# A change to a kernel

A Trainium2 kernel in raw Bass. Each change is traced through the code before it is run; then its result is given, and at the end why.

## The inputs

From the reference program:

~~~python
kernel_name = 'mk_flamingo_gated_d1_seqx_r4_ed6da2'
~~~

The reference program's inputs, by name, type and shape:

~~~text
x: float32 [8, 512, 512]
ctx_2048: float32 [8, 1601, 512]
g_xattn: float32 [1]
g_ffn: float32 [1]
L0_xattn_wq: float32 [512, 512]
L0_xattn_bq: float32 [512]
L0_xattn_wkv: float32 [1024, 512]
L0_xattn_bkv: float32 [1024]
L0_xattn_wp: float32 [512, 512]
L0_xattn_bp: float32 [512]
L0_ffn_gate_w: float32 [32, 512]
L0_ffn_gate_bias: float32 [32]
L0_ffn_w1: float32 [32, 512, 256]
L0_ffn_w2: float32 [32, 256, 512]
L0_ffn_w3: float32 [32, 512, 256]
L0_ffn_shared_gate: float32 [512, 512]
L0_ffn_shared_up: float32 [512, 512]
L0_ffn_shared_down: float32 [512, 512]
~~~

## The kernel

This version passes the check below. Parts that the changes do not touch are left out, as marked.

~~~python
from contextlib import ExitStack
import concourse.bass as bass
from concourse import mybir
FP32, FP16, BF16, I32, U32 = (mybir.dt.float32, mybir.dt.float16, mybir.dt.bfloat16,
                              mybir.dt.int32, mybir.dt.uint32)
ALU = mybir.AluOpType
ACT = mybir.ActivationFunctionType
X_AXIS = mybir.AxisListType.X
B, N, D = 8, 512, 512
M = 1601
HEADS, DH = 16, 32
P = 128
TT = N // P
DC = D // P
KT = (M + P - 1) // P
GROUPS, GH = 4, 4
PIECES = 4
PIECE = [M // PIECES + (1 if i < M % PIECES else 0) for i in range(PIECES)]
PIECE_AT = [sum(PIECE[:i]) for i in range(PIECES)]
E, TOPK, EGROUPS, EPG, CAP, F, FS = 32, 4, 4, 8, 128, 256, 512
TOK = B * N
FSC, FC = FS // P, F // P
KSPLIT = 3 * DH
SCALE = 1.0 / float(DH) ** 0.5
EPS = 1e-5
ROUND = 12582912.0
CT_SLOTS = 3
V_EARLY = min(6, (KT - 1) // 2)
V_LATE = 4
VAR_AT = 5
UN = 4
DMA = 16
def rows(t):
    return min(P, M - t * P)
def prep_tiles(g, step=None):
    score_max = [("max", g, j, qt, i) for j in range(GH) for qt in range(TT) for i in range(PIECES)]
    at = [[] for _ in range(KT)]
    at[0] = [("q", g)] + [("k", g, i) for i in range(PIECES // 2)]
    at[1] = [("k", g, i) for i in range(PIECES // 2, PIECES)]
    first, last = 3, KT - 2
    per = -(-len(score_max) // (last - first))
    for s in range(first, last):
        at[s] = score_max[(s - first) * per:(s - first + 1) * per]
    at[last] = [("maxT", g)]
    return at[step] if step is not None else [t for s in at for t in s]
def first_keys():
    return [key for key in prep_tiles(0) if key[0] == "k"]
def first_queries():
    left = [("v", t) for t in range(V_EARLY, KT - V_LATE)]
    return prep_tiles(0)[0:1] + left + [key for key in prep_tiles(0)[1:] if key[0] != "k"]
def values_after(t):
    return t // 2 - 1 if t % 2 == 0 and 0 <= t // 2 - 1 < V_EARLY else None
def setup_order():
    return ([("wqT", c) for c in range(DC)] + [("wpT", c) for c in range(DC)]
            + [("wkT", c) for c in range(DC)] + [("wvT", c) for c in range(DC)]
            + [("gateT",), ("swp",)])
def batch_order():
    order = []
    for t in range(KT):
        order.append(("ctxT", t))
        if values_after(t) is not None:
            order.append(("v", values_after(t)))
    order += first_keys()
    order += [("xT", c) for c in range(DC)] + [("sx",)]
    order += first_queries()
    for g in range(GROUPS):
        for kt in range(KT):
            if g + 1 < GROUPS:
                order += prep_tiles(g + 1, kt)
            if kt == 1 and g:
                order += [("oT", g - 1), ("sumT", g - 1)]
    order += [("oT", GROUPS - 1), ("sumT", GROUPS - 1)]
    order += [("oiT", c) for c in range(DC)] + [("y", t) for t in range(TT)]
    order += [("hT", c) for c in range(DC)] + [("logits",)]
    for f in range(FSC):
        order += [("gate", f), ("up", f)]
    order += [("cum",), ("total",)]
    order += [("down", t) for t in range(TT)]
    if len(order) % 2:
        order.append(("even",))
    return order
def expert_order():
    order = [("hgT", 0)]
    for u in range(UN):
        order += [("eg", u), ("eu", u)] + ([("hgT", u + 1)] if u + 1 < UN else []) + [("ey", u)]
    return order
class Ring:
    def __init__(self):
        self.n, self.base, self.per, at = {}, {}, {}, 0
        for stage, order, times in (("setup", setup_order(), 1), ("batch", batch_order(), B),
                                    ("expert", expert_order(), E // UN)):
            assert len(order) % 2 == 0 and len(set(order)) == len(order)
            for i, key in enumerate(order):
                self.n[(stage,) + key] = i
            self.base[stage], self.per[stage] = at // 2, len(order) // 2
            at += len(order) * times
    def bank(self, *key):
        return self.n[key] % 2
    def done(self, it, *key):
        stage = key[0]
        k = self.base[stage] + self.n[key] // 2 + 1
        return k if stage == "setup" else it * self.per[stage] + k
class Steps:
    def __init__(self, engine, sem, wait_carrier=None):
        self.engine, self.sem, self.wait_carrier = engine, sem, wait_carrier
        self.base, self.k, self.it, self.per = 0, 0, None, 0
    def mark(self, instruction):
        self.k += 1
        instruction.then_inc(self.sem, 1)
    def value(self):
        return self.base + self.k if self.it is None else self.it * self.per + (self.base + self.k)
    def settle(self):
        self.engine.wait_ge(self.sem, self.value())
    def carry_wait(self):
        self.engine.sem_inc(self.wait_carrier, 1)
    def enter(self, it, per):
        self.base, self.k, self.it, self.per = self.base + self.k, 0, it, per
    def leave(self, times):
        assert self.k <= self.per, (self.k, self.per)
        self.settle()
        if self.k < self.per:
            self.engine.sem_inc(self.sem, self.per - self.k)
        self.base, self.k, self.it = self.base + self.per * times, 0, None
def build(nc, x, ctx_in, g_xattn, g_ffn, wq, bq, wkv, bkv, wp, bp, gate_w, gate_bias, w1, w2, w3,
          shared_gate, shared_up, shared_down, out):
    x_v = x.rearrange("b (t p) d -> b p t d", p=P)
    out_v = out[0:TOK, :].rearrange("(b t p) d -> b p t d", p=P, t=TT)
    h_scr = nc.dram_tensor("h_rows", [TOK + CAP, D], FP32).ap()
    h_v = h_scr[0:TOK, :].rearrange("(b t p) d -> b p t d", p=P, t=TT)
    slot_scr = nc.dram_tensor("slot_rows", [E * CAP, 2], FP32).ap()
    slot_v = slot_scr.rearrange("(e c) w -> e c w", c=CAP)
    w1_v = w1.rearrange("e (c p) f -> e p c f", p=P)
    w3_v = w3.rearrange("e (c p) f -> e p c f", p=P)
    w2_v = w2.rearrange("e (c p) d -> e p c d", p=P)
    max_scr = nc.dram_tensor("max_rows", [2, GH * TT, P], FP16).ap()
    ring = Ring()
    ctx = ExitStack()
    with ctx:
        def sb(name, shape, dt):
            return ctx.enter_context(nc.sbuf_tensor(name, shape, dt))
        def sem(name):
            return ctx.enter_context(nc.semaphore(name))
        ident = sb("ident", [P, P], FP32)
        identb = sb("identb", [P, P], BF16)
        tri = sb("tri", [P, P], BF16)
        onesb = sb("onesb", [P, P], BF16)
        ones = sb("ones", [P, DH], FP32)
        lane = sb("lane", [P, E], FP32)
        eps = sb("eps", [P, 1], FP32)
        wqT = sb("wqT", [P, DC, D], BF16)
        wpT = sb("wpT", [P, DC, D], BF16)
        wkv_hi = sb("wkv_hi", [P, 2, DC, D], FP16)
        wkv_lo = sb("wkv_lo", [P, 2, DC, D], FP16)
        sg = sb("sg", [P, DC, FS], FP32)
        su = sb("su", [P, DC, FS], FP32)
        sd = sb("sd", [P, FSC, D], FP32)
        gateT = sb("gateT", [P, DC, E], FP32)
        gbias = sb("gbias", [P, E], FP32)
        swq = sb("swq", [P, 4], FP32)
        swp = sb("swp", [P, 4], FP32)
        swp_row = sb("swp_row", [P, D], FP32)
        bp_row = sb("bp_row", [P, D], FP32)
        bv_row = sb("bv_row", [P, D], FP32)
        bq_col = sb("bq_col", [P, 4], FP32)
        bk_col = sb("bk_col", [P, 4], FP32)
        tanhs = sb("tanhs", [P, 2], FP32)
        xin = sb("xin", [P, TT, D], FP32)
        work = sb("work", [P, TT, D], FP32)
        q_int = sb("q_int", [P, TT, D], BF16)
        qT_int = sb("qT_int", [P, DC, N], BF16)
        stats = sb("stats", [P, TT, 6], FP32)
        mv = sb("mv", [P, TT, 2], FP32)
        std = sb("std", [P, TT], FP32)
        rstd = sb("rstd", [P, TT], FP32)
        amax = sb("amax", [P, TT], FP32)
        sx = sb("sx", [P, TT], FP32)
        inv = sb("inv", [P, TT], FP32)
        so = sb("so", [P, TT], FP32)
        sx_row = sb("sx_row", [P, N], FP32)
        ctx_raw = sb("ctx_raw", [P, CT_SLOTS, D], FP32)
        ctx_hi_flat = sb("ctx_hi", [P, DC * M], FP16)
        ctx_hi = ctx_hi_flat[:, :].rearrange("p (c m) -> p c m", c=DC)
        ctx_lo_flat = sb("ctx_lo", [P, DC * M], FP16)
        ctx_lo = ctx_lo_flat[:, :].rearrange("p (c m) -> p c m", c=DC)
        v_sb = sb("v_sb", [P, KT, D], FP32)
        qf = sb("qf", [P, N], FP32)
        zero_rows = qf
        q_hi = sb("q_hi", [P, N], FP16)
        q_lo = sb("q_lo", [P, N], FP16)
        k_hi = sb("k_hi", [P, M], FP16)
        k_lo = sb("k_lo", [P, M], FP16)
        k_stack = sb("k_stack", [KSPLIT + 1, 2, GH, M], FP16)
        q_stack = sb("q_stack", [KSPLIT + 1, 2, GH, N], FP16)
        piece_max = sb("piece_max", [P, GH * TT, PIECES], FP32)
        row_max = sb("row_max", [P, GH * TT], FP32)
        max_row = sb("max_row", [GH * TT, P], FP16)
        probs = sb("probs", [P, 2, GH, N], FP32)
        oT_sb = sb("oT_sb", [P, N], FP32)
        sum_sb = sb("sum_sb", [P, N], FP32)
        gate_raw = sum_sb[0:E, :]
        rsum = sb("rsum", [P, TT, GH], FP32)
        hT, actT = probs[:, 0], probs[:, 1]
        sig, gsil = oT_sb, sum_sb
        onehot = v_sb[:, 8, :].rearrange("p (t k e) -> p t k e", t=TT, k=TOPK)
        picked = v_sb[:, 9, :].rearrange("p (t k e) -> p t k e", t=TT, k=TOPK)
        scores, biased, masked, cum = (v_sb[:, 10, i * TT * E:(i + 1) * TT * E].rearrange("p (t e) -> p t e", t=TT)
                                       for i in range(4))
        top8 = v_sb[:, 11, 0:TT * E].rearrange("p (t q e) -> p t q e", t=TT, q=EGROUPS)
        gsum = sb("gsum", [P, TT, 8], FP32)
        gtop = sb("gtop", [P, TT, 8], FP32)
        gidx = sb("gidx", [P, TT, 8], U32)
        gidxf = sb("gidxf", [P, TT, 2], FP32)
        geq = sb("geq", [P, TT, 2, EGROUPS], FP32)
        gmask = sb("gmask", [P, TT, EGROUPS], FP32)
        etop = sb("etop", [P, TT, 8], FP32)
        eidx = sb("eidx", [P, TT, 8], U32)
        eidxf = sb("eidxf", [P, TT, TOPK], FP32)
        chosen = sb("chosen", [P, TT, E], BF16)
        carry = sb("carry", [P, E], FP32)
        pos = sb("pos", [P, TT, TOPK], FP32)
        over = sb("over", [P, TT, TOPK], FP32)
        slotf = sb("slotf", [P, TT, TOPK], FP32)
        slot = sb("slot", [P, TT, TOPK], I32)
        wk = sb("wk", [P, TT, TOPK], FP32)
        wsum = sb("wsum", [P, TT], FP32)
        wrec = sb("wrec", [P, TT], FP32)
        payload = sb("payload", [P, TT, TOPK, 2], FP32)
        slot_init = sb("slot_init", [P, E, 2], FP32)
        payload_i = payload[:, :, :, :].bitcast(I32)
        token = sb("token", [P, TT, TOPK], FP32)
        def part(buf, first, count, pattern, **sizes):
            return buf[:, first:first + count, :].rearrange(pattern, **sizes)
# ... lines 233 to 245 left out
        s_ps = [ctx.enter_context(nc.psum_tensor(f"s_ps{j}", [P, 512], FP32)) for j in range(GH)]
        r_ps = [ctx.enter_context(nc.psum_tensor(f"r_ps{i}", [P, 512], FP32)) for i in range(2)]
        o_ps = ctx.enter_context(nc.psum_tensor("o_ps", [P, 512], FP32))
        sum_ps = ctx.enter_context(nc.psum_tensor("sum_ps", [P, 512], FP32))
# ... lines 250 to 309 left out
        def full(eng, it, *key):
            k = ring.bank(*key)
            eng.wait_ge(bank_full[k], ring.done(it, *key))
            return r_ps[k]
        def free_of(*key):
            return bank_free[ring.bank(*key)]
# ... lines 316 to 354 left out
                def stack_queries(g, r):
                    sp.wait_ge(q_split, b * GROUPS + g + 1)
                    for j in range(GH):
                        src = slice(j * DH, (j + 1) * DH)
                        for k, part in enumerate((q_hi, q_hi, q_lo)):
                            sp.dma_start(q_stack[k * DH:(k + 1) * DH, r, j, :], part[src, :]).then_inc(stack_in, DMA)
                def stack_keys(g, r):
                    sp.wait_ge(k_split, b * GROUPS + g + 1)
                    for j in range(GH):
                        src = slice(j * DH, (j + 1) * DH)
                        for k, part in enumerate((k_hi, k_lo, k_hi)):
                            sp.dma_start(k_stack[k * DH:(k + 1) * DH, r, j, :], part[src, :]).then_inc(stack_in, DMA)
# ... lines 367 to 395 left out
            def open_tile(it, *key):
                k = ring.bank(*key)
                pe.wait_ge(bank_free[k], ring.done(it, *key))
                return r_ps[k]
            def close(last, *key):
                last.then_inc(bank_full[ring.bank(*key)], 1)
# ... lines 402 to 428 left out
                def int_transposes(name):
                    for c in range(DC):
                        ps = open_tile(b, "batch", name, c)[:, :].bitcast(BF16)
                        for t in range(TT):
                            last = nc.tensor.transpose(ps[:, t * P:(t + 1) * P], q_int[:, t, c * P:(c + 1) * P], identb[:, :])
                        close(last, "batch", name, c)
                def values(t):
                    pe.wait_ge(ctx_lo_ready, b * KT + t + 1)
                    w = rows(t)
                    ps = open_tile(b, "batch", "v", t)
                    n = 0
                    for a, wt in ((ctx_hi, wkv_hi), (ctx_lo, wkv_hi), (ctx_hi, wkv_lo)):
                        for c in range(DC):
                            last = nc.tensor.matmul(ps[0:w, :], a[:, c, t * P:t * P + w], wt[:, 1, c, :],
                                                    start=(n == 0), stop=(n == 3 * DC - 1))
                            n += 1
                    close(last, "batch", "v", t)
                def late_value(i, n):
                    t = KT - V_LATE + i
                    a, wt = ((ctx_hi, wkv_hi), (ctx_lo, wkv_hi), (ctx_hi, wkv_lo))[n // DC]
                    w, c = rows(t), n % DC
                    last = nc.tensor.matmul(s_ps[i][0:w, :], a[:, c, t * P:t * P + w], wt[:, 1, c, :],
                                            start=(n == 0), stop=(n == 3 * DC - 1))
                    if n == 3 * DC - 1:
                        last.then_inc(late_v_ready, 1)
# ... lines 454 to 483 left out
                def scores_of(g, kt, j):
                    w = rows(kt)
                    if kt == 0 and j == 0:
                        pe.wait_ge(max_in, b * GROUPS * DMA + (g + 1) * DMA)
                    pe.wait_ge(probs_ready, b * GROUPS * KT * GH + (g * KT + kt) * GH + j + 1)
                    nc.tensor.matmul(s_ps[j][0:w, :], k_stack[:, g % 2, j, kt * P:kt * P + w],
                                     q_stack[:, g % 2, j, :], start=True, stop=True).then_inc(scores_ready, 1)
# ... lines 491 to 504 left out
                def heads_out(g):
                    pe.wait_ge(heads_copied, b * GROUPS + g + 2)
                    ps = open_tile(b, "batch", "oT", g)
                    for t in range(TT):
                        last = nc.tensor.transpose(ps[:, t * P:(t + 1) * P], oT_sb[:, t * P:(t + 1) * P], ident[:, :])
                    close(last, "batch", "oT", g)
                    ps = open_tile(b, "batch", "sumT", g)
                    for t in range(TT):
                        last = nc.tensor.matmul(ps[:, t * GH:(t + 1) * GH], sum_sb[:, t * P:(t + 1) * P],
                                                ident[:, ::DH], start=True, stop=True)
                    close(last, "batch", "sumT", g)
# ... lines 516 to 619 left out
                def rows_transposed(u):
                    pe.wait_ge(e_rows_in[u], it * DMA + DMA)
                    ps = open_tile(it, "expert", "hgT", u)
                    for c in range(DC):
                        last = nc.tensor.transpose(ps[:, c * P:(c + 1) * P], e_rows[u][:, c * P:(c + 1) * P], ident[:, :])
                    close(last, "expert", "hgT", u)
# ... lines 626 to 666 left out
                def int_copies(name):
                    for c in range(DC):
                        ps = full(act, b, "batch", name, c)[:, :].bitcast(BF16)
                        nc.scalar.copy(qT_int[:, c, :], ps[:, 0:N]).then_inc(evac_act, 1)
                        act.wait_ge(evac_act, b * (2 * DC + 1) + (c + 1 if name == "xT" else DC + 1 + c + 1))
                        act.sem_inc(free_of("batch", name, c), 1)
# ... lines 673 to 686 left out
                def exps(g, kt):
                    w = rows(kt)
                    half = (g * KT + kt) % 2
                    act.wait_ge(probs_used, b * GROUPS * KT + g * KT + kt + 1)
                    for j in range(GH):
                        act.wait_ge(scores_ready, b * GROUPS * KT * GH + (g * KT + kt) * GH + j + 1)
                        nc.scalar.activation(probs[0:w, half, j, :], s_ps[j][0:w, :], ACT.Exp).then_inc(probs_ready, 1)
                def copy_heads(g):
                    act.wait_ge(probs_used, b * GROUPS * KT + (g + 1) * KT + 2)
                    step.mark(nc.scalar.copy(oT_sb[:, :], o_ps[:, :]))
                    nc.scalar.copy(sum_sb[:, :], sum_ps[:, :]).then_inc(heads_copied, 1)
# ... lines 698 to 741 left out
                def copy_rows(u):
                    ps = full(act, it, "expert", "hgT", u)
                    nc.scalar.copy(e_rowsT[:, u % 2, :, :].rearrange("p c n -> p (c n)"), ps[:, :]
                                   ).then_inc(free_of("expert", "hgT", u), 1)
# ... lines 746 to 752 left out
        def _(dve):
            step = Steps(dve, dve_step, dve_wait_carrier)
            V = nc.vector
            def row_scales(src, scale_out):
                step.mark(V.tensor_reduce(out=amax[:, :], in_=src[:, :, :], op=ALU.max, axis=X_AXIS, apply_absolute_value=True))
                step.settle()
                step.mark(V.tensor_scalar(scale_out[:, :], amax[:, :], 1.0 / 127.0, 1e-8, ALU.mult, ALU.max))
                step.settle()
                step.mark(V.reciprocal(inv[:, :], scale_out[:, :]))
                step.settle()
            def quantise_rows(src, tiles):
                for t in tiles:
                    step.mark(V.tensor_scalar(src[:, t, :], src[:, t, :], inv[:, t:t + 1], 127.0, ALU.mult, ALU.min))
                step.settle()
                for t in tiles:
                    step.mark(V.tensor_scalar(src[:, t, :], src[:, t, :], -127.0, ROUND, ALU.max, ALU.add))
                step.settle()
                for t in tiles:
                    last = V.tensor_scalar(q_int[:, t, :], src[:, t, :], ROUND, None, ALU.subtract)
                    if t < TT - 1:
                        step.mark(last)
                return last
            def quantise(src, scale_out):
                row_scales(src, scale_out)
                return quantise_rows(src, range(TT))
# ... lines 778 to 806 left out
                def variances():
                    for t in range(TT):
                        step.mark(V.bn_stats(stats[:, t, :], xin[:, t, :]))
                    step.settle()
                    step.carry_wait()
                    for t in range(TT):
                        last = V.bn_aggr(mv[:, t, :], stats[:, t, :])
                        if t < TT - 1:
                            step.mark(last)
                    last.then_inc(var_ready, 1)
                def inverse_std(n):
                    dve.wait_ge(std_ready, b * 2 + n)
                    step.mark(V.reciprocal(rstd[:, :], std[:, :]))
                    step.settle()
                def normalised(t):
                    return V.tensor_scalar(work[:, t, :], xin[:, t, :], mv[:, t, 0:1], rstd[:, t:t + 1],
                                           ALU.subtract, ALU.mult)
# ... lines 824 to 893 left out
                def value_tile(t):
                    w = rows(t)
                    ps = full(dve, b, "batch", "v", t)
                    V.tensor_tensor(v_sb[0:w, t, :], ps[0:w, :], bv_row[0:w, :], ALU.add).then_inc(free_of("batch", "v", t), 1)
# ... lines 898 to 1013 left out
                def swiglu(f):
                    dve.wait_ge(sig_ready, b * FSC + f + 1)
                    pg = r_ps[ring.bank("batch", "gate", f)]
                    V.tensor_tensor(gsil[:, :], pg[:, :], sig[:, :], ALU.mult).then_inc(free_of("batch", "gate", f), 1)
                    dve.wait_ge(free_of("batch", "gate", f), ring.done(b, "batch", "gate", f) + 1)
                    pu = full(dve, b, "batch", "up", f)
                    V.tensor_tensor(actT[:, f, :], pu[:, :], gsil[:, :], ALU.mult).then_inc(act_ready, 1)
                    dve.wait_ge(act_ready, b * FSC + f + 1)
                    dve.sem_inc(free_of("batch", "up", f), 1)
# ... lines 1023 to 1031 left out
                def add_shared(t):
                    ps = full(dve, b, "batch", "down", t)
                    V.scalar_tensor_tensor(out=xin[:, t, :], in0=ps[:, :], scalar=tanhs[:, 1:2], in1=xin[:, t, :],
                                           op0=ALU.mult, op1=ALU.add).then_inc(free_of("batch", "down", t), 1)
# ... lines 1036 to 1076 left out
        def _(pool):
            step = Steps(pool, pool_step, pool_wait_carrier)
            G = nc.gpsimd
# ... lines 1080 to 1127 left out
            def gather(it, u):
                pool.wait_ge(e_slots_in[u], it * DMA + DMA)
                key = ("expert", "hgT", u)
                pool.wait_ge(bank_full[ring.bank(*key)], it * ring.per["expert"] + ring.done(0, *key) - ring.per["expert"])
                step.carry_wait()
                G.indirect_dma_start(out=e_rows[u][:, :], out_offset=None, in_=h_scr,
                                     in_offset=bass.IndirectOffsetOnAxis(ap=e_slots[u][:, 0:1].bitcast(I32), axis=0),
                                     bounds_check=TOK + CAP - 1, oob_is_err=True).then_inc(e_rows_in[u], DMA)
            def add_rows(it, u):
                pool.wait_ge(e_y_ready, it * UN + u + 1)
                step.carry_wait()
                G.indirect_dma_start(out=out, out_offset=bass.IndirectOffsetOnAxis(ap=e_slots[u][:, 0:1].bitcast(I32), axis=0),
                                     in_=e_y[u % 2][:, :], in_offset=None, bounds_check=TOK + CAP - 1, oob_is_err=True,
                                     compute_op=ALU.add).then_inc(rows_added, DMA)
            def finish(it, u):
                pool.wait_ge(rows_added, it * UN * DMA + (u + 1) * DMA)
                pool.sem_inc(experts_done, 1)
# ... lines 1145 to 1156 left out
_INS = ["x", "ctx_2048", "g_xattn", "g_ffn", "L0_xattn_wq", "L0_xattn_bq", "L0_xattn_wkv", "L0_xattn_bkv",
        "L0_xattn_wp", "L0_xattn_bp", "L0_ffn_gate_w", "L0_ffn_gate_bias", "L0_ffn_w1", "L0_ffn_w2", "L0_ffn_w3",
        "L0_ffn_shared_gate", "L0_ffn_shared_up", "L0_ffn_shared_down"]
def kernel(**inputs):
# ... lines 1161 to 1165 left out
    for name in _INS:
        a = np.ascontiguousarray(inputs[name])
        arrays[f"in_{name}"] = a
        args.append(nc.dram_tensor(f"in_{name}", a.shape, mybir.dt.from_np(a.dtype), kind="ExternalInput").ap())
    out = nc.dram_tensor("out_rows", (TOK + CAP, D), FP32, kind="ExternalOutput").ap()
# ... lines 1171 to 1178 left out
~~~

## The check

Each version is built for the chip and then run in the instruction-level simulator with its race detector on. The run must end, and the outputs must be finite and agree with the reference within bounds. A version can fail by a data race, a semaphore race, a deadlock, NaN or inf, wrong values, a read of memory that it has not written, or a refusal by the build. The simulator fills memory that was never written with NaN and refuses most reads of bytes that still belong to an earlier tile.

## Change 1, to the kernel above

~~~diff
--- before.py
+++ after.py
@@ -25,7 +25,7 @@
 EPS = 1e-5
 ROUND = 12582912.0
 CT_SLOTS = 3
-V_EARLY = min(6, (KT - 1) // 2)
+V_EARLY = min(7, (KT + 1) // 2)
 V_LATE = 4
 VAR_AT = 5
 UN = 4
~~~

### Trace

1. The diff has one hunk with one line: `V_EARLY = min(6, (KT - 1) // 2)` becomes `min(7, (KT + 1) // 2)`. It touches `values_after`, `first_queries`, and through them the keys of `batch_order`, the ring's bank parity and done counts, and the writers of `v_sb` tiles 0 to 12.

2. Values. `KT = (1601 + 127) // 128 = 13`. Before: `min(6, 6) = 6`. After: `min(7, 7) = 7`. `V_LATE = 4`, so the late tiles are `t = KT - V_LATE + i` = 9, 10, 11, 12.

3. Which tiles does the early path produce? `return t // 2 - 1 if t % 2 == 0 and 0 <= t // 2 - 1 < V_EARLY else None`, with `for t in range(KT)` in `batch_order`.
- t = 0 gives -1, hence None; t = 1 is odd.
- t = 2 gives 0, and t = 6 gives 2.
- t = 12, the last trip, gives 5.

Index 6 needs t = 14, and the loop ends at 12. The early path therefore yields 0 to 5 whether the bound is 6 or 7.

4. Which tiles does the middle path produce? `left = [("v", t) for t in range(V_EARLY, KT - V_LATE)]` was `range(6, 9)`, that is 6, 7, 8. It is now `range(7, 9)`, that is 7, 8. Early 0 to 5, middle 7 to 8 and late 9 to 12 leave tile 6 without a key.

5. Could a duplicate or parity assertion stop the build? `Ring` asserts an even length and unique keys. The batch list before the change:
- 13 + 6 (contexts, early values), 4 (keys), 5 (xT, sx), 1 + 3 + 65 (first queries);
- 3 × 70 (later groups), 8 (oT, sumT), 4 + 4 (oiT, y), 5 (hT, logits), 8 (gate, up), 2, 4.

The sum is 342, which is even. After the change it is 341, so `order.append(("even",))` restores 342. No key repeats, and the assertions close.

6. Does the new `("even",)` key starve a bank? It takes index 341, bank 1. `done` counts it in `per["batch"] = 171`, so something must increment `bank_full[1]` and `bank_free[1]` for it once per batch. No printed line uses that key; the loop ends of the engines are left out. If it goes unserved, bank 1 runs one count short and a later batch's `open_tile` would wait for ever. That stays open, and it could only bite after the whole first batch.

7. Do the shifted banks break an ordinary consumer? The tile after the missing one moves down by one index, so the parities of all later keys flip. `open_tile`, `full`, `free_of` and `close` all take the bank from `ring.bank(*key)`, and `open_tile` and `full` the count from `ring.done`. For example `swiglu` reads `r_ps[ring.bank("batch", "gate", f)]` and waits for that key's own done count plus 1. Printed users follow the flip.

8. Could another printed line write `v_sb[:, 6, :]`? `value_tile(t)` writes `v_sb[0:w, t, :]` after `full(dve, b, "batch", "v", t)`, which needs the key `("batch", "v", t)` in `ring.n`. With t = 6 that lookup would raise a KeyError, so a build that proceeds never calls it for 6. `late_value` serves t = 9 to 12 only. The aliases `onehot`, `picked`, `scores` and `top8` lie in tiles 8 to 11. No printed writer of tile 6 remains.

9. Is tile 6 read? `v_sb` is `[P, KT, D]`, and `scores_of` and `exps` run with `kt` as an index scaled by `KT` per group, so the softmax covers all 13 key tiles. The body of `weighted` is left out, so its exact operand line is unseen. The probabilities of key tile 6 (rows 768 to 895) have no other values to multiply. In batch 0, group 0, kt = 6 the matmul would take `v_sb[:, 6, :]` as an operand. Those bytes have never been written, so the simulator holds NaN there.

10. Does a wait catch it first? PE's later `open_tile` waits concern keys that exist, so they are met without tile 6. A wait written against `("batch", "v", 6)` would be a KeyError at build; whether one exists is in the omitted lines.

11. Weighing. The certain fault is that tile 6 of the values has no producer: early stops at 5 and the middle begins at 7. Its first reader is the weighted sum of the first batch's first group, ahead of any shortage from `("even",)` in a later batch. The forecast is a read of never-written `v_sb` bytes. A refusal through the missing key or a hang over the filler key is less likely.

Verdict before the run: it reads memory that it has not written, or goes out of bounds (chance of passing: 3 in 100).

### Result

The version read memory that it had not written, or went out of bounds.

~~~text
RuntimeError: Attempt to read data for sbuf tensor v_sb (id: 46) accessed memory that's uninitialized
~~~

## Trying a fix

Steps 3, 4 and 9 found this fault: the uninitialized bytes of `v_sb` are value tile 6, between early 0 to 5 and middle 7 to 8. The repair must supply a seventh early trip; lowering the middle range to 6 would cancel the larger `V_EARLY`.

~~~diff
--- before.py
+++ after.py
@@ -50,4 +50,6 @@
     return prep_tiles(0)[0:1] + left + [key for key in prep_tiles(0)[1:] if key[0] != "k"]
 def values_after(t):
+    if t >= KT - 2:
+        return t - KT + V_EARLY
     return t // 2 - 1 if t % 2 == 0 and 0 <= t // 2 - 1 < V_EARLY else None
 def setup_order():
~~~

Trips 2 to 10 give tiles 0 to 4, trip 11 gives 5 and trip 12 gives 6, so tiles 0 to 12 all have a producer. The batch list returns to 342 keys without a filler key. The first keys, `xT` and `sx` change banks; a left-out line that fixes a bank, or does not call `values_after` on odd trips, could still fail. The likely engine loops follow the helper, so passing is favoured. Chance of passing: 77 in 100.

The patched version passed the check.

The run confirms that thirteen produced tiles cure the read, with the left-out callers accepting a value after trip 11; it was not run on a chip. Nothing of the change is given up: seven values are early. Against the kernel at the top, `("ctxT", 12)`, `("v", 5)` and `("q", 0)` change banks besides the keys that the forecast lists. The new branch fits 7 and 13: with `V_EARLY` = 6, trips 10 and 11 would both give tile 4.

## Why change 1 failed

The rule comes from the code: every tile of `v_sb` must be listed by exactly one of the three ranges, and the upper end of the early one is what `values_after` can reach, not what `V_EARLY` asks for.

The original `(KT - 1) // 2` = 6 protected these lines: it is exactly the number of even `t` from 2 to 12.

On a chip (not run), context rows 768 to 895 would get stale bytes instead of values, so the result would be wrong there too.

The trace in hindsight. Steps 3 and 4 decided it, and both hold. The recounts hold too: 342 keys before, 341 after plus one filler, 171 per bank per batch, rows 768 to 895.

Step 9 rested on the left-out `weighted`, and step 8 on the unseen caller of `value_tile`; the message confirms an unwritten read but not the tile. The pass of the patched version, which adds the missing tile, supports tile 6. Step 10's doubt is settled: no missing-key error or wait came first.

Step 6's doubt about `("even",)` is not settled, since the run stopped on the read. The patched version does not have it: 7 early and 2 middle values again make 342 keys, so no filler is appended.

To carry over. When a constant both caps a generator of work items and starts the range that continues it, list the indices the generator can really reach and check that the ranges together cover every tile once.
